# A change to a kernel

A Trainium2 kernel in Tile. Each change is traced through the code before it is run; then its result is given, and at the end why.

## The inputs

From the reference program:

~~~python
kernel_name = 'mk_recurrent_d2_jaxref_r4_4bec4d'
~~~

The reference program's inputs, by name, type and shape:

~~~text
L0_attn_out: float32 [4, 1024, 256]
L0_attn_W_write: float32 [256, 256]
L0_attn_W_read: float32 [256, 256]
L0_attn_W_alpha: float32 [2, 256]
L0_attn_W_beta: float32 [2, 256]
L0_attn_A_log: float32 [2]
L0_attn_dt_bias: float32 [2]
L0_ffn_Wr1: float32 [256, 64]
L0_ffn_br1: float32 [64]
L0_ffn_Wr2: float32 [64, 8]
L0_ffn_br2: float32 [8]
L0_ffn_Ws1: float32 [256, 1024]
L0_ffn_bs1: float32 [1024]
L0_ffn_Ws2: float32 [1024, 256]
L0_ffn_bs2: float32 [256]
L0_ffn_We1: float32 [8, 256, 1024]
L0_ffn_be1: float32 [8, 1024]
L0_ffn_We2: float32 [8, 1024, 256]
L0_ffn_be2: float32 [8, 256]
L1_attn_in_proj_w: float32 [1024, 256]
L1_attn_conv_w: float32 [512, 1, 4]
L1_attn_conv_b: float32 [512]
L1_attn_x_proj_w: float32 [48, 512]
L1_attn_dt_proj_w: float32 [512, 16]
L1_attn_dt_proj_b: float32 [512]
L1_attn_A_log: float32 [512, 16]
L1_attn_D_skip: float32 [512]
L1_attn_out_proj_w: float32 [256, 512]
L1_ffn_w1_w: float32 [1024, 256]
L1_ffn_w1_s: float32 [1024]
L1_ffn_w2_w: float32 [1024, 256]
L1_ffn_w2_s: float32 [1024]
L1_ffn_h1_w: float32 [1024, 1024]
L1_ffn_h1_s: float32 [1024]
L1_ffn_h2_w: float32 [1024, 1024]
L1_ffn_h2_s: float32 [1024]
L1_ffn_w3_w: float32 [256, 1024]
L1_ffn_w3_s: float32 [256]
~~~

## The kernel

This version passes the check below. Parts that the changes do not touch are left out, as marked.

~~~python
from contextlib import ExitStack, contextmanager
from itertools import chain
from types import SimpleNamespace
import concourse.bass as bass
from concourse import mybir
from concourse._compat import with_exitstack
F32 = mybir.dt.float32
F32R = mybir.dt.float32r
I32 = mybir.dt.int32
AF = mybir.ActivationFunctionType
ALU = mybir.AluOpType
AX = mybir.AxisListType
PSUM = bass.MemoryType.PSUM
DRAM = bass.MemoryType.DRAM
P = 128
B, T, D = 4, 1024, 256
NT = B * T // P
NC = T // P
H = 2
E = 8
FF = 1024
NF = FF // P
DI = 512
NCH = DI // P
NS = 16
BLK = 512
NBLK = B * T // BLK
TPB = BLK // P
LN_EPS = 1e-5
MASKED = -1e30
def rsqrt_cols(nc, pool, out, v, n):
    t = pool.tile([P, n], F32, tag="rsq", name="rsq")
    i = out.bitcast(I32)
    nc.vector.tensor_scalar(i, v.bitcast(I32), 1, None, ALU.logical_shift_right)
    nc.vector.tensor_scalar(i, i, -1, 0x5F3759DF, ALU.mult, ALU.add)
    for _ in range(4):
        nc.vector.tensor_tensor(t, out, out, ALU.mult)
        nc.vector.scalar_tensor_tensor(t, t, -0.5, v, ALU.mult, ALU.mult)
        nc.vector.scalar_tensor_tensor(out, t, 1.5, out, ALU.add, ALU.mult)
def layernorm(nc, pool, x, n):
    st = pool.tile([P, n, 6], F32, tag="lnst", name="lnst")
    mv = pool.tile([P, n, 2], F32, tag="lnmv", name="lnmv")
    ve = pool.tile([P, n], F32, tag="lnve", name="lnve")
    r = pool.tile([P, n], F32, tag="lnr", name="lnr")
# ... lines 45 to 63 left out
    yield nc.scalar.activation(m, m, AF.Ln, bias=1.0)
# ... lines 65 to 67 left out
    def __init__(self, tc, n):
        self.tc, self.now = tc, None
        self.next = [tc.cur_priority + i * 1000000 for i in range(n)]
    @contextmanager
    def __call__(self, n):
        tc, outer = self.tc, self.now
        if outer is not None:
            self.next[outer] = tc.cur_priority
        tc.cur_priority, self.now = self.next[n], n
        yield
        self.next[n], self.now = tc.cur_priority, outer
        tc.cur_priority = max(self.next) if outer is None else self.next[outer]
def over(ap, axis, n):
    ap = ap.unsqueeze(axis)
    shape = list(ap.shape)
    shape[axis] = n
    return ap.to_broadcast(shape)
PIECES = ("ew0", "ew1", "ew2", "ew3")
TS = 256
NTL = 2 * B * T // TS + E - 1
SB = 32
GC = 2
NQ = B * T // TS
def split(nc, pool, shape, src, tag, bufs=None):
    t = pool.tile([P, 2, *shape], F32R, tag=tag, name=tag, bufs=bufs)
    nc.scalar.copy(t[:, 0], src)
    nc.vector.tensor_tensor(t[:, 1], src, t[:, 0].bitcast(F32), ALU.subtract)
    return t
def split_weight(nc, pool, src, hi, lo=None, start=None):
    w = pool.tile([P, FF], F32, tag="pw", name="pw", bufs=1)
# ... lines 98 to 100 left out
    h = pool.tile([P, FF], F32R, tag="ph", name="ph", bufs=1)
    nc.scalar.copy(h, w)
    nc.sync.dma_start(out=hi, in_=h.bitcast(F32))
    r = pool.tile([P, FF], F32R, tag="pl", name="pl", bufs=1)
# ... lines 105 to 108 left out
def products(nc, out, terms):
    n = len(terms)
    for i, (l, r) in enumerate(terms):
        last = nc.tensor.matmul(out=out, lhsT=l, rhs=r, start=i == 0, stop=i == n - 1)
    return last
def after(tc, ins, first):
    tc.add_manual_dep(
        ins.ins, first.ins.name,
        mybir.DependencyInfo(mybir.DependencyClass.Sync, mybir.DependencyReason.DATA),
        reason="order",
    )
class Layer0:
    def __init__(self, tc, a, const, dram):
        self.tc, self.nc, self.a, self.const = tc, tc.nc, a, const
        rows = lambda name, n=B * T: dram.tile([n, D], F32, tag=name, name=name)
        self.xnd, self.vd, self.sd, self.shd = rows("xnd"), rows("vd"), rows("sd"), rows("shd")
        self.xTd = dram.tile([NBLK, 2, P, 2, BLK], F32, tag="xTd", name="xTd")
        self.cd = dram.tile([2, NT * H, P], F32, tag="cd", name="cd")
        self.ktd = dram.tile([NT, H, P, P], F32, tag="ktd", name="ktd")
        self.xyd = dram.tile([NT, 2 * H, P, SB], F32, tag="xyd", name="xyd")
        self.xs, self.ys = rows("xs", NTL * TS), rows("ys", NTL * TS)
    def pools(self, ctx):
        tc, nc, a = self.tc, self.nc, self.a
        pool = lambda name, bufs, **k: ctx.enter_context(tc.tile_pool(name=name, bufs=bufs, **k))
# ... lines 133 to 135 left out
        def ld(name, shape, src):
            t = keep.tile(shape, F32, tag=name, name=name)
            nc.scalar.dma_start(out=t, in_=src)
            return t
# ... lines 140 to 143 left out
        self.steps = ld("steps", [P, NQ + NTL + 1], a["steps"])
        self.ones = keep.tile([P, P], F32, tag="ones", name="ones")
        nc.gpsimd.memset(self.ones, 1.0)
        col = lambda n: keep.tile([P, NT, H], F32, tag=n, name="col")
# ... lines 148 to 150 left out
        self.wab = cp.tile([P, 2, NT], F32, tag="wab", name="wab")
        self.pos = cp.tile([P, 2, NT], I32, tag="pos", name="pos")
        self.eid = keep.tile([P, NTL], I32, tag="eid", name="eid")
        self.psa = pool("psa", 4, space=PSUM)
        self.psm = pool("psm", 1, space=PSUM)
    def ps(self, shape):
        return self.psa.tile(shape, F32, tag="att", name="att")
    def stage_a(self):
        nc, ident, a, tc = self.nc, self.const["ident"], self.a, self.tc
        flat = lambda c: c.rearrange("p t h -> p (t h)")
        with ExitStack() as ctx:
            sp, s1 = (ctx.enter_context(tc.tile_pool(name=n, bufs=b)) for n, b in (("sa2", 2), ("sa1", 1)))
            zero = s1.tile([P, 3 * D], F32, name="zero")
# ... lines 164 to 166 left out
            ss = s1.tile([P, NT * H], F32, name="ss")
            ab = s1.tile([P, NT, 4], F32, name="ab")
            lg = self.psm.tile([P, NT, E], F32, tag="pt", name="lg")
            for k in range(NBLK):
                t0 = k * TPB
                rows = lambda d: d[bass.ds(t0 * P, BLK), :].rearrange("(t p) d -> p t d", p=P)
                x = sp.tile([P, TPB, D], F32, tag="x", name="x", bufs=3)
# ... lines 174 to 176 left out
                sq = sp.tile([P, TPB * H, P], F32, tag="sq", name="sq", bufs=1)
# ... lines 178 to 200 left out
                hr = sp.tile([64, BLK], F32, tag="hr", name="hr")
# ... lines 202 to 207 left out
                for t in range(TPB):
# ... lines 209 to 213 left out
                    vt = sp.tile([P, D], F32, tag="vt", name="vt")
# ... lines 215 to 225 left out
            z = s1.tile([P, NT, H], F32, name="z")
            nc.vector.tensor_tensor(z, ab[:, :, 2:4], over(self.hb[:, 0:2], 1, NT), ALU.add)
            dt = s1.tile([P, NT, H], F32, name="dt")
            me = [s1.tile([P, NT, H], F32, name=n) for n in ("m", "e")]
            for _ in softplus(nc, nc.gpsimd, me.pop, me.pop(), dt, z, 0.0):
                pass
            na = s1.tile([P, H], F32, name="na")
# ... lines 233 to 242 left out
            ecum = s1.tile([P, NT, H], F32, name="ecum")
# ... lines 244 to 246 left out
            for i, m in enumerate((self.cum, ecum)):
                nc.tensor.transpose(ct[:, i, :], flat(m), ident)
            cr = s1.tile([NT * H, 2, P], F32, name="cr")
            nc.vector.tensor_copy(cr, ct)
            nc.sync.dma_start(out=self.cd.rearrange("w r k -> r w k"), in_=cr)
            self.route(s1, sp, lg)
    def split_input(self, keep, pool, src, n, tag):
        w = pool.tile([P, 2, n], F32, tag="w_" + tag, name="w", bufs=1)
        self.nc.scalar.dma_start(out=w, in_=src.rearrange("(c p) e -> p c e", p=P))
        return split(self.nc, keep, [2, n], w, tag)
    def route(self, s1, sp, lg):
        nc = self.nc
        big = lambda name: s1.tile([P, NT, E], F32, name=name)
        gt, cnt, pos, own = big("gt"), big("cnt"), big("pos"), big("own")
        r = s1.tile([P, NT], F32, name="r")
        nc.vector.tensor_tensor(gt, lg, over(self.hb[:, 4 : 4 + E], 1, NT), ALU.add)
        nc.vector.tensor_reduce(r, gt, AX.X, ALU.max)
        nc.vector.tensor_tensor(gt, gt, over(r, 2, E), ALU.subtract)
        nc.scalar.activation(gt, gt, AF.Exp)
# ... lines 266 to 269 left out
        for b in range(NBLK):
            gb = gt[:, bass.ts(b, TPB), :]
            gj, gi = over(gb, 2, E), over(gb, 3, E)
            above = sp.tile([P, TPB, E, E], F32, tag="above", name="above")
            tied = sp.tile([P, TPB, E, E], F32, tag="tied", name="tied")
# ... lines 275 to 287 left out
        strict = s1.tile([P, P], F32, name="strict")
        nc.vector.tensor_tensor(strict, self.masks[:, 0, :], self.const["ident"], ALU.subtract)
        nc.tensor.matmul(out=pp[:, 0, :], lhsT=strict, rhs=cf, start=True, stop=True)
        nc.tensor.matmul(out=pp[:, 1, :], lhsT=self.ones, rhs=cf, start=True, stop=True)
        upto = s1.tile([P, E, NT], F32, name="upto")
        tot = pp[:, 1, :].rearrange("p (t e) -> p e t", e=E)
# ... lines 294 to 300 left out
        more = s1.tile([P, E, NQ], F32, name="more")
        nc.vector.tensor_tensor(
            more, over(upto[:, :, NT - 1], 2, NQ), over(self.steps[:, 0:NQ], 1, E), ALU.is_gt
        )
        nt, end = s1.tile([P, E], F32, name="nt"), s1.tile([P, E], F32, name="end")
        nc.vector.tensor_reduce(nt, more, AX.X, ALU.add)
        nc.vector.tensor_tensor_scan(end, self.ones[:, 0:E], nt, 0.0, ALU.mult, ALU.add)
        first = s1.tile([P, E], F32, name="first")
# ... lines 309 to 312 left out
        ab = s1.tile([P, 2, NT], F32, name="pab")
        nc.vector.tensor_tensor(own, pos, cnt, ALU.mult)
        nc.vector.tensor_reduce(ab[:, 1, :], own, AX.X, ALU.max)
        nc.vector.tensor_scalar(cnt, cnt, -float(NTL * TS), float(NTL * TS), ALU.mult, ALU.add)
        nc.vector.tensor_tensor(own, own, cnt, ALU.add)
# ... lines 318 to 324 left out
        past = s1.tile([P, NTL, E - 1], F32, name="past")
        nc.vector.tensor_tensor(
            past, over(end[:, 0 : E - 1], 1, NTL), over(self.steps[:, NQ : NQ + NTL], 2, E - 1), ALU.is_le
        )
        ei = s1.tile([P, NTL], F32, name="ei")
        nc.vector.tensor_reduce(ei, past, AX.X, ALU.add)
        nc.vector.tensor_scalar(ei, ei, float(P), self.steps[:, NQ + NTL :], ALU.mult, ALU.add)
        nc.vector.tensor_copy(self.eid, ei)
    def scatter(self):
        nc, tc = self.nc, self.tc
        self.scattered = []
        for t in range(0, NT, 2):
            x = self.w2.tile([P, 2, D], F32, tag="xg", name="xg")
# ... lines 338 to 340 left out
            for j in range(2):
                for i in range(2):
# ... lines 343 to 348 left out
                    )
                    tc.declare_no_dep(ins.ins, group="scatter", reason="rows of their own")
                    tc.add_to_no_dep_group("scatter", ins.ins)
                    self.scattered.append(ins)
    def expert(self, weights, xT, out):
# ... lines 354 to 357 left out
        for f0 in range(0, NF, 2):
            ph = self.psm.tile([P, 2, TS], F32, tag="ph", name="ph", bufs=2)
            h = self.w3.tile([P, 2, TS], F32, tag="h", name="h")
# ... lines 361 to 368 left out
        po = self.psm.tile([P, 2, D], F32, tag="po", name="po")
# ... lines 370 to 374 left out
        y = self.w2.tile([P, 2, D], F32, tag="y", name="y")
        nc.vector.tensor_tensor(y, po, over(b2, 1, 2), ALU.add)
        return nc.sync.dma_start(out=out.rearrange("(t p) d -> p t d", p=P), in_=y)
    def weights(self, load):
        nc, parts = self.nc, []
        for n, eng in zip(PIECES, (nc.vector, nc.gpsimd, nc.vector, nc.gpsimd)):
            src = self.a[n]
            raw = self.wt.tile([P, src.shape[1]], F32, tag="raw", name="raw")
            load(raw, src)
            if n == PIECES[0]:
                bias = self.w2.tile([P, NF + D], F32, tag="bias", name="bias")
                nc.scalar.copy(bias, raw[:, FF:])
            hi = self.wh.tile([P, FF], F32R, tag="hi", name="hi")
            lo = self.wh.tile([P, FF], F32R, tag="lo", name="lo")
            nc.scalar.copy(hi, raw[:, 0:FF])
            eng.tensor_tensor(lo, raw[:, 0:FF], hi.bitcast(F32), ALU.subtract)
            parts.append((hi, lo))
        view = lambda ts, n: [[t.rearrange("p (n m) -> p n m", n=n) for t in two] for two in ts]
        return view(parts[:2], 2), bias[:, 0:NF], view(parts[2:], NF // 2), bias[:, NF:]
    def shared(self):
        nc = self.nc
        w = self.weights(lambda t, src: nc.sync.dma_start(out=t, in_=src[E * P :, :]))
        for i in range(B * T // TS):
            xT = self.w2.tile([P, 2, 2, TS], F32R, tag="xt", name="xT")
            k, j = i // (BLK // TS), i % (BLK // TS)
            for v in range(2):
                nc.sync.dma_start(
                    out=xT[:, v].bitcast(F32), in_=self.xTd[k, v, :, :, bass.ts(j, TS)]
                )
            self.expert(w, xT, self.shd[bass.ts(i, TS), :])
    def tiles(self):
        nc, ident = self.nc, self.const["ident"]
        for i in range(NTL):
            w = self.weights(lambda t, src: nc.gpsimd.indirect_dma_start(
                out=t, out_offset=None, in_=src,
                in_offset=bass.IndirectOffsetOnAxis(ap=self.eid[:, i : i + 1], axis=0),
            ))
            x = self.w2.tile([P, 2, D], F32, tag="xg", name="xg")
            ins = nc.sync.dma_start(
                out=x, in_=self.xs[bass.ts(i, TS), :].rearrange("(t p) d -> p t d", p=P)
            )
            for one in self.scattered:
                after(self.tc, ins, one)
            pt = self.psm.tile([P, 2, TS], F32, tag="pt", name="pt")
            for d in range(2):
                for j in range(2):
                    nc.tensor.transpose(pt[:, d, bass.ts(j, P)], x[:, j, bass.ts(d, P)], ident)
            self.expert(w, split(nc, self.w2, [2, TS], pt, "xt"), self.ys[bass.ts(i, TS), :])
    def delta_pools(self, ctx):
        pool = lambda name, bufs: ctx.enter_context(self.tc.tile_pool(name=name, bufs=bufs))
        self.d1, self.d2, self.dk = pool("d1", 1), pool("d2", 2), pool("dk", 2 * GC * B)
        self.carry, self.S = [None] * B, [None] * B
        self.low = []
        for i in range(2):
            t = self.d1.tile([P, H, P], F32, tag=f"low{i}", name="low")
            self.nc.gpsimd.memset(t, 0.0)
            self.low.append(t)
        self.kept = {}
    def keys(self, c):
        nc, ident = self.nc, self.const["ident"]
        d1, d2, dk = self.d1, self.d2, self.dk
        dec = d1.tile([P, B, H, P], F32, tag="dec", name="dec")
        rows = self.cd[0].rearrange("(b c h) k -> c b (h k)", b=B, h=H)[c]
        nc.sync.dma_start(out=dec.rearrange("p b h k -> p b (h k)"), in_=rows.partition_broadcast(P))
        for b in range(B):
            for h in range(H):
                nc.vector.scalar_tensor_tensor(
                    dec[:, b, h, :], dec[:, b, h, :], self.cum[:, b * NC + c, h : h + 1],
                    self.masks[:, 1, :], ALU.subtract, ALU.min,
                )
        nc.scalar.activation(dec, dec, AF.Exp)
        for b in range(B):
            t = b * NC + c
            x = d2.tile([P, H, P], F32, tag="x", name="x")
            nc.sync.dma_start(out=x.rearrange("p h k -> p (h k)"), in_=self.xnd[bass.ts(t, P), :])
            nc.vector.tensor_tensor(x, x, over(self.rn[:, t, :], 2, P), ALU.mult)
            kT = dk.tile([P, H, P + 1], F32, tag="kT", name="kT")
            if c == 0:
                nc.gpsimd.memset(kT[:, :, 0:1], 0.0)
            else:
                nc.gpsimd.tensor_copy(kT[:, :, 0:1], self.carry[b])
            pt = self.ps([P, H, P])
            for h in range(H):
                nc.tensor.transpose(pt[:, h, :], x[:, h, :], ident)
            nc.vector.tensor_copy(kT[:, :, 1 : P + 1], pt)
            self.carry[b] = d2.tile([P, H, 1], F32, tag=f"carry{b}", name="carry")
            nc.gpsimd.tensor_copy(self.carry[b], kT[:, :, P : P + 1])
            pg = self.ps([P, H, P + 1])
            for h in range(H):
                nc.tensor.matmul(
                    out=pg[:, h, :], lhsT=kT[:, h, 0:P], rhs=kT[:, h, :], start=True, stop=True
                )
            KT = d2.tile([P, H, P], F32, tag="KT", name="KT")
            for h in range(H):
                nc.vector.scalar_tensor_tensor(
                    KT[:, h, :], pg[:, h, 0:P], self.beta[:, t, h : h + 1], dec[:, b, h, :],
                    ALU.mult, ALU.mult,
                )
            nc.sync.dma_start(out=self.ktd[c * B + b].rearrange("h j i -> j h i"), in_=KT)
            IT = dk.tile([P, H, P], F32, tag="IT", name="IT")
            nc.vector.tensor_tensor(IT, pg[:, :, 1 : P + 1], dec[:, b], ALU.mult)
            self.kept[b, c] = kT, IT
    def solve(self, c0):
        nc, d1 = self.nc, self.d1
        n = GC * B * H
        q = P // SB
        mats = slice(c0 * B, (c0 + GC) * B)
        kt = self.ktd[mats].rearrange("t h j i -> (t h) j i")
        K = d1.tile([q * n, SB, SB], F32, tag="sk", name="sk")
        X = d1.tile([q * n, SB, SB], F32, tag="sx", name="sx")
        tmp = d1.tile([q * n, SB * SB // 4], F32, tag="stt", name="stt")
        for i in range(q):
            nc.sync.dma_start(
                out=K[bass.ts(i, n)], in_=kt[:, bass.ts(i, SB), bass.ts(i, SB)]
            )
        nc.vector.tensor_scalar(X.rearrange("p i j -> p j i"), K, -1.0, None, ALU.mult)
        nc.vector.memset(X.rearrange("p i j -> p (i j)")[:, 0 :: SB + 1], 1.0)
        for k in range(1, SB - 1):
            m = SB - 1 - k
            t = tmp[:, 0 : m * k].rearrange("p (i j) -> p i j", j=k)
            nc.vector.tensor_tensor(
                t, over(K[:, k, k + 1 :], 2, k), over(X[:, k, 0:k], 1, m), ALU.mult
            )
            nc.vector.tensor_tensor(X[:, k + 1 :, 0:k], X[:, k + 1 :, 0:k], t, ALU.subtract)
        nc.scalar.copy(K, X.rearrange("p i j -> p j i"))
        for w, t in enumerate((X, K)):
            dst = self.xyd[mats, w * H : (w + 1) * H].rearrange("t h (q i) j -> q t h (i j)", q=q)
            for i in range(q):
                nc.sync.dma_start(out=dst[i], in_=t[bass.ts(i, n)].rearrange("p i j -> p (i j)"))
    def delta(self, b, c):
        nc, ident = self.nc, self.const["ident"]
        d1, d2 = self.d1, self.d2
        t = b * NC + c
        kT, IT = self.kept.pop((b, c))
        rows = bass.ts(t, P)
        sc = lambda col, h: col[:, t, h : h + 1]
        v = d2.tile([P, H, P], F32, tag="v", name="v")
        nc.scalar.dma_start(out=v.rearrange("p h k -> p (h k)"), in_=self.vd[rows, :])
        KT = d2.tile([P, H, P], F32, tag="KT2", name="KT2")
        nc.sync.dma_start(out=KT, in_=self.ktd[c * B + b].rearrange("h j i -> j h i"))
        q = P // SB
        blocks = d2.tile([P, 2 * H, SB], F32, tag="blocks", name="blocks")
        nc.sync.dma_start(out=blocks, in_=self.xyd[c * B + b].rearrange("w p j -> p w j"))
        xy = d2.tile([P, 2 * H, P], F32, tag="xy", name="xy")
        own = self.masks[:, 3, E * E : E * E + q]
        nc.gpsimd.tensor_tensor(
            xy.rearrange("p w (q j) -> p w q j", q=q), over(blocks, 2, q),
            own.unsqueeze(1).unsqueeze(3).to_broadcast([P, 2 * H, q, SB]), ALU.mult,
        )
        cols = lambda m, i: m.rearrange("p w (n two j) -> p w n two j", two=2, j=SB)[:, :, :, i, :]
        low = self.low[t % 2]
        pk = self.ps([P, H, 2, SB])
        for h in range(H):
            nc.tensor.matmul(
                out=pk[:, h], lhsT=KT[:, h, :], rhs=cols(xy, 0)[:, h], start=True, stop=True
            )
        nc.vector.tensor_tensor(
            cols(low, 0), pk, cols(over(self.masks[:, 2, :], 1, H), 0), ALU.mult
        )
        pp = self.ps([P, 2, H, 2, SB])
        for h in range(H):
            nc.tensor.matmul(
                out=pp[:, 0, h], lhsT=xy[:, H + h, :], rhs=cols(low, 0)[:, h], start=True, stop=True
            )
            nc.tensor.matmul(
                out=pp[:, 1, h], lhsT=low[:, h, :], rhs=cols(xy, 1)[:, H + h], start=True, stop=True
            )
        for i in range(2):
            part = cols(xy[:, i * H : (i + 1) * H], i)
            nc.vector.tensor_tensor(part, part, pp[:, i], ALU.subtract)
        hp = P // 2
        pk = self.ps([P, H, hp])
        for h in range(H):
            nc.tensor.matmul(out=pk[:, h, :], lhsT=KT[:, h, :], rhs=xy[:, h, 0:hp], start=True, stop=True)
        last = d2.tile([P, H, hp], F32, tag="last", name="last")
        nc.scalar.copy(last[hp:], pk[hp:])
        pp = self.ps([hp, H, hp])
        for h in range(H):
            nc.tensor.matmul(
                out=pp[:, h, :], lhsT=last[hp:, h, :], rhs=xy[hp:, H + h, hp:], start=True, stop=True
            )
        corner = xy[0:hp, H:, hp:]
        nc.vector.tensor_tensor(corner, corner, pp, ALU.subtract)
        S = self.S[b]
        if c > 0:
            pr = self.ps([P, H, P])
            for h in range(H):
                nc.tensor.matmul(out=pr[:, h, :], lhsT=kT[:, h, 0:P], rhs=S[:, h, :], start=True, stop=True)
            for h in range(H):
                nc.vector.scalar_tensor_tensor(
                    v[:, h, :], pr[:, h, :], sc(self.necum, h), v[:, h, :], ALU.mult, ALU.add
                )
        pn = self.ps([P, H, P])
        for h in range(H):
            nc.tensor.matmul(out=pn[:, h, :], lhsT=xy[:, H + h, :], rhs=v[:, h, :], start=True, stop=True)
        vn = d2.tile([P, H, P], F32, tag="vn", name="vn")
        for h in range(H):
            nc.scalar.activation(vn[:, h, :], pn[:, h, :], AF.Copy, scale=sc(self.beta, h))
        if c < NC - 1:
            pw = self.ps([P, H, P])
            for h in range(H):
                nc.tensor.transpose(pw[:, h, :], kT[:, h, 0:P], ident)
            wkp = d2.tile([P, H, P], F32, tag="wkp", name="wkp")
            for h in range(H):
                nc.scalar.activation(wkp[:, h, :], pw[:, h, :], AF.Copy, scale=sc(self.etail, h))
        po = self.ps([P, H, P])
        if c > 0:
            rkd = d2.tile([P, H, P], F32, tag="rkd", name="rkd")
# ... lines 583 to 585 left out
            )
            nc.gpsimd.tensor_tensor(rkd, rkd, kT[:, :, 1 : P + 1], ALU.mult)
        for h in range(H):
            if c > 0:
                nc.tensor.matmul(out=po[:, h, :], lhsT=S[:, h, :], rhs=rkd[:, h, :], start=True, stop=False)
            nc.tensor.matmul(out=po[:, h, :], lhsT=vn[:, h, :], rhs=IT[:, h, :], start=c == 0, stop=True)
        oT = d2.tile([P, H, P], F32, tag="oT", name="oT")
        nc.scalar.copy(oT, po)
        pq = self.ps([P, D])
# ... lines 595 to 598 left out
        xr = d2.tile([P, D], F32, tag="xr", name="xr")
        nc.scalar.dma_start(out=xr, in_=self.xnd[rows, :])
        nc.vector.tensor_tensor(xr, pq, xr, ALU.add)
        nc.sync.dma_start(out=self.sd[rows, :], in_=xr)
        if c < NC - 1:
            pu = self.ps([P, H, P])
            for h in range(H):
                nc.tensor.matmul(out=pu[:, h, :], lhsT=wkp[:, h, :], rhs=vn[:, h, :], start=True, stop=True)
            if c == 0:
                self.S[b] = d1.tile([P, H, P], F32, tag=f"S{b}", name="S")
                nc.vector.tensor_copy(self.S[b], pu)
            else:
                for h in range(H):
                    nc.vector.scalar_tensor_tensor(
                        S[:, h, :], S[:, h, :], sc(self.etot, h), pu[:, h, :], ALU.mult, ALU.add
                    )
    def deltas(self):
        for c0 in range(0, NC + GC, GC):
            if c0 < NC:
                for c in range(c0, c0 + GC):
                    self.keys(c)
                self.solve(c0)
            for c in range(max(c0 - GC, 0), c0):
                for b in range(B):
                    self.delta(b, c)
NWT = 22
NWS = 3
FFN_STEPS = 25
FRONT_STEPS = 30
LANES = (5, 3, 4, 6)
FT = 4
AB = 2
BCB = 2
ACTB = 2
NACT = 11
STB = 4
WST = 3
UB = 4
XC = 3
YPE = 2
U_POOL = (0, 1, 2, 4, 6)
U_LAST = (0, 1, 2, 3, 4, 5, 6, 7)
S_LAST = 8
W1C, W2C, H1C, H2C, W3C, INC, OPC = 0, 2, 4, 12, 20, 22, 24
class Layer1:
    def __init__(self, tc, a, x1d, out, const, dram, lane, l0):
        self.tc, self.nc, self.a, self.x1d, self.out, self.const = tc, tc.nc, a, x1d, out, const
        self.lane, self.l0 = lane, l0
        self.wd = dram.tile([NWT + 2 * NWS, P, FF], F32, tag="wd", name="wd")
        self.s1d = dram.tile([B * T, D], F32, tag="s1d", name="s1d")
    def prepare(self, pool):
        nc = self.nc
        start = lambda ins: after(self.tc, ins, self.l0.scattered[-1])
        self.inexact = self.const["pool"].tile([P, 1], F32, tag="inexact", name="inexact")
        worst = pool.tile([P, NWT], F32, tag="worst", name="worst", bufs=1)
        for i in range(NWT, NWT + NWS):
            split_weight(nc, pool, self.a["wl1"][i], self.wd[i], self.wd[i + NWS], start)
        for i in range(NWT):
            lo = split_weight(nc, pool, self.a["wl1"][i], self.wd[i], None, start)
            nc.vector.tensor_reduce(
                worst[:, i : i + 1], lo, AX.X, ALU.max, apply_absolute_value=True
            )
        nc.vector.tensor_reduce(self.inexact, worst, AX.X, ALU.max)
    def pools(self, ctx):
        tc, nc, a = self.tc, self.nc, self.a
        pool = lambda name, bufs, **k: ctx.enter_context(tc.tile_pool(name=name, bufs=bufs, **k))
        self.keep = keep = pool("keep1", 1)
        ld = lambda name, shape, src: (
            (t := keep.tile(shape, F32, tag=name, name="ld")), nc.scalar.dma_start(out=t, in_=src)
# ... lines 668 to 676 left out
        self.na = keep.tile([P, NCH, NS], F32, tag="na", name="na")
        nc.scalar.activation(self.na.rearrange("p c s -> p (c s)"), par[:, 28:92], AF.Exp)
        nc.vector.tensor_scalar(self.na, self.na, -1.0, None, ALU.mult)
        self.sc = par[:, 92:124].rearrange("p (m f) -> p m f", f=NF)
        self.dd = keep.tile([P, YPE, P], F32, tag="dd", name="dd")
        for c in range(YPE):
            nc.vector.tensor_scalar(
                self.dd[:, c, :], self.const["ident"], self.ds[:, c : c + 1], None, ALU.mult
            )
        self.hist = keep.tile([P, NCH, 3], F32, tag="hist", name="hist")
        self.state = keep.tile([P, NCH, NS], F32, tag="state", name="state")
# ... lines 688 to 690 left out
        self.psx = pool("psx", 2, space=PSUM)
        self.rows = pool("rows", 2, space=DRAM)
    def split(self, keep, name, src, shape):
        nc = self.nc
        w = self.m1.tile(shape, F32, tag="y", name="w")
        nc.scalar.dma_start(out=w, in_=src)
        hi = keep.tile(shape, F32R, tag=name + "h", name="hi")
        lo = keep.tile(shape, F32R, tag=name + "l", name="lo")
        nc.scalar.copy(hi, w)
        nc.vector.tensor_tensor(lo, w, hi.bitcast(F32), ALU.subtract)
        return hi, lo
    def dt_weights(self, keep):
        nc = self.nc
        w = self.m1.tile([48, DI], F32, tag="y", name="w")
        nc.scalar.dma_start(out=w, in_=self.a["dtp"])
        st = keep.tile([48, DI], F32R, tag="dtp", name="dtp")
        nc.scalar.copy(st, w)
        hi = self.m1.tile([48, DI], F32R, tag="xh", name="hi")
        nc.scalar.copy(hi, w)
        lo = self.m1.tile([48, DI], F32R, tag="xl", name="lo")
        nc.vector.tensor_tensor(lo, w, hi.bitcast(F32), ALU.subtract)
        nc.sync.dma_start(out=st[16:32, :].bitcast(F32), in_=lo[16:32, :].bitcast(F32))
        return st
    def weight(self, i, pool=None):
        w = (pool or self.wst).tile([P, FF], F32R, tag="w", name="w")
        self.nc.sync.dma_start(out=w.bitcast(F32), in_=self.wd[i])
        return w
    def halves(self, pool=None):
        t = (pool or self.act).tile(
            [P, 2, BLK], F32R, tag="act", name="act", bufs=ACTB if pool else None
        )
        return t[:, 0, :], t[:, 1, :]
    def px(self, shape):
        return self.psx.tile(shape, F32, tag="px", name="px")
    def in_proj(self, half, xh, xl):
        wh, wl = self.weight(INC + half, self.wmb), self.weight(INC + NWS + half, self.wmb)
        wh, wl = (w.rearrange("p (c e) -> p c e", c=2) for w in (wh, wl))
        for c in range(NCH):
            pp = self.px([P, BLK])
            cs = bass.ts(c, P)
            last = products(self.nc, pp, [
                (w[:, d, cs], x[:, d, :]) for d in range(2) for w, x in ((wh, xh), (wh, xl), (wl, xh))
            ])
            yield pp, last
    def tokens(self, d, k, t, n):
        return d[bass.ds((k * TPB + t) * P, n * P), :].rearrange("(t p) d -> p t d", p=P)
    def two(self, k, tag):
        if k > 0:
            return self.m1.tile([P, 2, D], F32, tag=tag, name=tag)
        t = self.m0.tile([P, BLK + 4], F32, tag="xc", name=tag, bufs=XC)
        return t[:, 0:BLK].rearrange("p (t d) -> p t d", t=2)
    def spare(self, k):
        return self.nc.gpsimd if k > 0 else self.nc.vector
    def gather(self, k):
        nc, l0 = self.nc, self.l0
        gs = self.m1.tile([P, TPB, D], F32, tag="fg", name="fg")
# ... lines 747 to 764 left out
    def parts(self, b):
        b.xh, b.xl = (self.m1.tile([P, 2, BLK], F32R, tag=n, name=n) for n in ("xh", "xl"))
    def norm(self, k, gs, b):
        nc, m1, l0, ident = self.nc, self.m1, self.l0, self.const["ident"]
        for t in range(0, TPB, 2):
            s, x = self.two(k, "fr"), self.two(k, "fx")
# ... lines 771 to 782 left out
            for d in range(2):
                for i in range(2):
                    nc.tensor.transpose(pt[:, d, bass.ts(i, P)], x[:, i, bass.ts(d, P)], ident)
            if k == 0:
                cols = bass.ds(t * P, 2 * P)
# ... lines 788 to 799 left out
    def start(self, k, b, acts, waits):
# ... lines 801 to 803 left out
        if k > 0:
            self.parts(b)
            for v, t in enumerate((b.xh, b.xl)):
                nc.sync.dma_start(out=t.bitcast(F32), in_=self.l0.xTd[k, v])
        y = b.y = m1.tile([P, NCH, BLK], F32, tag="y", name="y")
        for c, (pp, _) in enumerate(self.in_proj(0, b.xh, b.xl)):
            xc = self.m0.tile([P, BLK + 4], F32, tag="xc", name="xc", bufs=XC)
# ... lines 811 to 825 left out
        b.szd = self.rows.tile([NCH, P, BLK], F32, tag="szd", name="szd")
        run, sz, src = [], [], []
        for c, (pp, last) in enumerate(self.in_proj(1, b.xh, b.xl)):
            sz.append(self.m0.tile([P, BLK], F32, tag="st", name="sz", bufs=STB))
# ... lines 830 to 836 left out
        for i in range(NCH):
            cv = y[:, i, :]
            run.append(nc.scalar.activation(cv, cv, AF.Silu, bias=self.cb[:, i : i + 1]))
        for one in waits:
            after(self.tc, run[0], one)
        run += [one() for one in acts]
# ... lines 843 to 845 left out
        for one in run[1:]:
            after(self.tc, one, run[0])
        yield
    def project(self, k, b):
# ... lines 850 to 862 left out
        ds = self.m0.tile([48, BLK], F32R, tag="xc", name="ds", bufs=XC)
        nc.scalar.copy(ds, pd[0:48, :])
        nc.vector.tensor_tensor(ds[32:48, :], pd[32:48, :], ds[32:48, :].bitcast(F32), ALU.subtract)
        xd = self.m0.tile([96, BLK], F32, tag="xc", name="xd", bufs=XC)
        nc.scalar.copy(xd[64:96, :], pd[64:96, :])
        b.xdd = self.rows.tile([2 * NS, BLK], F32, tag="xdd", name="xdd")
        nc.sync.dma_start(out=b.xdd, in_=xd[64:96, :])
        yield
        dt = b.dt = self.md.tile([P, NCH, BLK], F32, tag="dt", name="dt")
        dtx = b.dtx = self.md.tile([P, NCH, BLK], F32, tag="dtx", name="dtx")
        e = lambda: self.m0.tile([P, BLK], F32, tag="xc", name="e", bufs=XC)
# ... lines 874 to 887 left out
        for one in parts:
# ... lines 889 to 893 left out
    def states(self, k, b):
        nc, m2 = self.nc, self.m2
        first = k % (T // BLK) == 0
        b.yp = [self.psy.tile([P, BLK], F32, tag=f"y{c}", name="yp") for c in range(YPE)]
# ... lines 898 to 900 left out
        b.acc = m2.tile([P, NCH - YPE, BLK], F32, tag="acc", name="acc")
# ... lines 902 to 911 left out
        pair = lambda tag, n: m2.tile([P, 2, BLK], F32, tag=tag, name=tag, bufs=n)
        for s in range(NS):
            bc = m2.tile([P, 2, 1, BLK], F32, tag="bc", name="bc", bufs=BCB)
# ... lines 915 to 945 left out
    def gated(self, b):
        nc = self.nc
        b.yg = self.m1.tile([P, YPE, BLK], F32, tag="yg", name="yg")
        for c in range(NCH):
# ... lines 950 to 953 left out
            else:
                sz = self.m0.tile([P, BLK], F32, tag="st", name="sz", bufs=STB)
# ... lines 956 to 962 left out
    def end(self, k, b, g):
        nc, m2 = self.nc, self.m2
        wh, wl = self.weight(OPC, self.wmb), self.weight(OPC + NWS, self.wmb)
        for t in range(0, TPB, 2):
            pp = self.px([P, 2, D])
            for j in range(2):
                yhl = self.m0.tile([P, 2, NCH, P], F32R, tag="act", name="yhl", bufs=ACTB)
# ... lines 970 to 982 left out
            st = self.m0.tile([P, 2, D], F32, tag="st", name="st", bufs=STB)
            nc.scalar.copy(st, pp)
            nc.scalar.dma_start(out=self.tokens(self.s1d, k, t, 2), in_=st)
            xt = self.m1.tile([P, 2, D], F32, tag="fx", name="xt")
# ... lines 987 to 991 left out
    def pf(self):
        return self.psf.tile([P, BLK], F32, tag="pf", name="pf")
    def tmp(self):
        return self.m2.tile([P, BLK], F32, tag="ft", name="ft", bufs=FT)
    def together(self, acts, last):
        for i in acts:
            after(self.tc, i, last)
    def parted(self, t):
        hi, lo = self.halves()
        self.nc.scalar.copy(hi, t)
        self.nc.vector.tensor_tensor(lo, t, hi.bitcast(F32), ALU.subtract)
        return hi, lo
    def ffn(self, b):
# ... lines 1005 to 1057 left out
        b.gd = self.rows.tile([2, P, 2, D], F32, tag="gd", name="gd")
# ... lines 1059 to 1097 left out
    def gate(self, b):
        g = self.m1.tile([P, TPB, D], F32, tag="gd", name="gd")
        return g, self.nc.scalar.dma_start(
            out=g.rearrange("p (u t) d -> p u t d", u=2), in_=b.gd.rearrange("u p t d -> p u t d")
        )
    def run(self):
        nc = self.nc
        blocks = [SimpleNamespace() for _ in range(NBLK)]
        def advance(lane, g):
            with self.lane(lane):
                return next(g, True)
        def begin():
            gs, _ = yield from self.gather(0)
            nc.scalar.activation(gs, gs, AF.Silu)
            self.parts(blocks[0])
            yield from self.norm(0, gs, blocks[0])
            yield from self.start(0, blocks[0], [], [])
            yield from self.project(0, blocks[0])
            gs, _ = yield from self.gather(1)
            nc.scalar.activation(gs, gs, AF.Silu)
            yield from self.norm(1, gs, None)
        def finish():
            yield from self.gated(blocks[-1])
            g, _ = self.gate(blocks[-1])
            nc.scalar.activation(g, g, AF.Silu)
            yield from self.end(NBLK - 1, blocks[-1], g)
        def drain(lane, g):
            while not advance(lane, g):
                pass
# ... lines 1127 to 1144 left out
class General:
    def __init__(self, tc, a, l1, const):
        self.tc, self.nc, self.a, self.l1, self.const = tc, tc.nc, a, l1, const
    def needed(self, ctx):
        tc, nc = self.tc, self.nc
        pool = ctx.enter_context(tc.tile_pool(name="gflag", bufs=1))
        psum = ctx.enter_context(tc.tile_pool(name="gps", bufs=1, space=PSUM))
        one = pool.tile([P, 1], F32, tag="one", name="one")
        nc.gpsimd.memset(one, 1.0)
        some = pool.tile([P, 1], F32, tag="some", name="some")
        nc.vector.tensor_scalar(some, self.l1.inexact, 0.0, None, ALU.is_gt)
        p = psum.tile([1, 1], F32, tag="p", name="p")
        nc.tensor.matmul(out=p, lhsT=some, rhs=one, start=True, stop=True)
        n = pool.tile([1, 1], I32, tag="n", name="n")
        nc.vector.tensor_copy(n, p)
        return nc.values_load(n[0:1, 0:1], min_val=0, max_val=P)
    def run(self):
        tc, nc, a, ident = self.tc, self.nc, self.a, self.const["ident"]
        with ExitStack() as ctx:
            pool = lambda name, bufs, **k: ctx.enter_context(tc.tile_pool(name=name, bufs=bufs, **k))
            one, two, act = pool("g1", 1), pool("g2", 2), pool("gact", 2)
            psum = pool("gpsum", 4, space=PSUM)
            ps = lambda: psum.tile([P, BLK], F32, tag="ps", name="ps")
            par = one.tile([P, 32], F32, tag="par", name="gpar")
            nc.sync.dma_start(out=par, in_=a["par"][:, 92:124])
            sc = par.rearrange("p (m f) -> p m f", f=NF)
            w3s = one.tile([P, D], F32, tag="w3s", name="gw3s")
            nc.sync.dma_start(out=w3s, in_=a["w3s"])
            w = one.tile([P, NWT, FF], F32, tag="w", name="gw")
            for i in range(NWT):
                nc.sync.dma_start(out=w[:, i, :], in_=a["wl1"][i])
            def wide(base, per, f, xs):
                p, n = ps(), len(xs)
                c = w[:, base + f // per, :].rearrange("p (c e) -> p c e", c=n)
                products(nc, p, [(c[:, d, bass.ts(f % per, P)], xs[d]) for d in range(n)])
                return p
            for k in range(NBLK):
                rows = lambda d: d[bass.ts(k, BLK), :].rearrange("(t p) d -> p t d", p=P)
                x1 = two.tile([P, TPB, D], F32, tag="x1", name="gx1")
                nc.sync.dma_start(out=x1, in_=rows(self.l1.x1d))
                x = two.tile([P, TPB, D], F32, tag="x", name="gx")
                nc.vector.tensor_copy(x, x1)
                layernorm(nc, two, x, TPB)
                xT = two.tile([P, 2, BLK], F32, tag="xT", name="gxT")
# ... lines 1189 to 1194 left out
                h = act.tile([P, NF, BLK], F32, tag="h", name="gh")
# ... lines 1196 to 1203 left out
                for i, base in ((2, H1C), (3, H2C)):
                    nxt = act.tile([P, NF, BLK], F32, tag="h", name="gh")
# ... lines 1206 to 1211 left out
                s = two.tile([P, TPB, D], F32, tag="s", name="gs")
                nc.sync.dma_start(out=s, in_=rows(self.l1.s1d))
                for t in range(TPB):
# ... lines 1215 to 1219 left out
                    g = two.tile([P, D], F32, tag="g", name="gg")
# ... lines 1221 to 1226 left out
def two_layers(ctx: ExitStack, tc, a, out):
    nc = tc.nc
    cpool = ctx.enter_context(tc.tile_pool(name="const", bufs=1))
    ident = cpool.tile([P, P], F32, tag="ident", name="ident")
    nc.sync.dma_start(out=ident, in_=a["ident"])
    const = {"ident": ident, "pool": cpool}
    dpool = ctx.enter_context(tc.tile_pool(name="scratch", bufs=1, space=DRAM))
    x1d = dpool.tile([B * T, D], F32, tag="x1d", name="x1d")
# ... lines 1235 to 1237 left out
    with ExitStack() as c0:
        with lane(0):
            l0.pools(c0)
        prep = c0.enter_context(tc.tile_pool(name="prep", bufs=2))
# ... lines 1242 to 1262 left out
def shape_constants():
    import numpy as np
    i, j = np.arange(P)[:, None], np.arange(P)[None, :]
    m = np.zeros((P, 4, P), np.float32)
    m[:, 0] = i <= j
    m[:, 1] = np.where(j > i, 0.0, MASKED)
    m[:, 2] = (i // (2 * SB) == j // (2 * SB)) & (i // SB % 2 == 1) & (j // SB % 2 == 0)
    r = np.arange(E)
    m[:, 3, : E * E] = (r[None, :] < r[:, None]).reshape(-1)
    m[:, 3, E * E : E * E + P // SB] = i // SB == np.arange(P // SB)[None, :]
    return m
def expert_rows(g, f0):
    import numpy as np
    al = lambda k, n: np.concatenate([g[f0 + k + "e" + n], g[f0 + k + "s" + n][None]])
    w1 = al("W", "1").reshape(E + 1, 2, P, 2, FF // 2).transpose(3, 0, 2, 1, 4)
    w2 = al("W", "2").reshape(E + 1, 2, NF // 2, P, D).transpose(1, 0, 3, 2, 4)
    b1 = al("b", "1").reshape(E + 1, NF, P).transpose(0, 2, 1)
    b2 = np.broadcast_to(al("b", "2")[:, None], (E + 1, P, D))
    w = [v.reshape((E + 1) * P, FF) for v in (*w1, *w2)]
    b = np.concatenate([b1, b2], 2).reshape((E + 1) * P, NF + D)
    return dict(zip(PIECES, [np.concatenate([w[0], b], 1), *w[1:]]))
def weights1(g, l1, f1):
    import numpy as np
    def chunks(w, n):
        k, m = w.shape
        return w.reshape(k // P, P, n, m // n).transpose(2, 1, 0, 3).reshape(n, P, -1)
    def rows(w):
        return w.reshape(-1, 4, P, D).transpose(0, 2, 1, 3).reshape(-1, P, FF)
    return np.concatenate(
# ... lines 1292 to 1297 left out
def x_proj_rows(w):
    import numpy as np
    w = np.concatenate([w[0:NS]] * 3 + [np.zeros((NS, w.shape[1]), w.dtype), w[NS:]])
    return w.reshape(-1, NCH, P).transpose(2, 1, 0).reshape(P, -1)
# ... lines 1302 to 1347 left out
def kernel(**inputs):
# ... lines 1349 to 1353 left out
    a = {
        n[3:]: nc.dram_tensor(n, v.shape, mybir.dt.from_np(v.dtype), kind="ExternalInput").ap()
        for n, v in arrays.items()
    }
    out = nc.dram_tensor("out_x", (B * T, D), F32, kind="ExternalOutput").ap()
# ... lines 1359 to 1363 left out
~~~

## The check

Each version is built for the chip and then run in the instruction-level simulator with its race detector on. The run must end, and the outputs must be finite and agree with the reference within bounds. A version can fail by a data race, a semaphore race, a deadlock, NaN or inf, wrong values, a read of memory that it has not written, or a refusal by the build. The simulator fills memory that was never written with NaN and refuses most reads of bytes that still belong to an earlier tile. Tile gives a tile its slot at its first write; tiles of one tag take their slots in the order in which the code first writes them, while other ready work may be reordered; a deadlock over slots is found when the kernel is built. The race detector takes semaphore waits and drains, with what follows from them, as order. Queue order serves between TensorE's matmuls and transposes, except in the row-tile case below; on another engine it does not order a compute instruction's write after an earlier compute instruction's read, whatever the distance. It also counts as data races, when nothing orders them, two engines on one PSUM bank and 32-partition quadrant, reads included; two matmuls from different row tiles of one tiling mode into one bank and quadrant; and two Pool instructions in which different Q7 cores both read or both write the same 16 partitions, the cores being counted from each operand's start partition. A wait on an engine's compute instruction covers its earlier compute instructions. Most reads of SBUF or PSUM bytes last written under another tensor's name are refused, padding included.

## Change 1, to the kernel above

~~~diff
--- before.py
+++ after.py
@@ -429,7 +429,7 @@
             t = self.d1.tile([P, H, P], F32, tag=f"low{i}", name="low")
             self.nc.gpsimd.memset(t, 0.0)
             self.low.append(t)
-        self.kept = {}
+        self.kept, self.inverses = {}, {}
     def keys(self, c):
         nc, ident = self.nc, self.const["ident"]
         d1, d2, dk = self.d1, self.d2, self.dk
@@ -501,15 +501,9 @@
             dst = self.xyd[mats, w * H : (w + 1) * H].rearrange("t h (q i) j -> q t h (i j)", q=q)
             for i in range(q):
                 nc.sync.dma_start(out=dst[i], in_=t[bass.ts(i, n)].rearrange("p i j -> p (i j)"))
-    def delta(self, b, c):
-        nc, ident = self.nc, self.const["ident"]
-        d1, d2 = self.d1, self.d2
+    def inverse(self, b, c):
+        nc, d2 = self.nc, self.d2
         t = b * NC + c
-        kT, IT = self.kept.pop((b, c))
-        rows = bass.ts(t, P)
-        sc = lambda col, h: col[:, t, h : h + 1]
-        v = d2.tile([P, H, P], F32, tag="v", name="v")
-        nc.scalar.dma_start(out=v.rearrange("p h k -> p (h k)"), in_=self.vd[rows, :])
         KT = d2.tile([P, H, P], F32, tag="KT2", name="KT2")
         nc.sync.dma_start(out=KT, in_=self.ktd[c * B + b].rearrange("h j i -> j h i"))
         q = P // SB
@@ -521,6 +515,8 @@
             xy.rearrange("p w (q j) -> p w q j", q=q), over(blocks, 2, q),
             own.unsqueeze(1).unsqueeze(3).to_broadcast([P, 2 * H, q, SB]), ALU.mult,
         )
+        self.inverses[b, c] = xy
+        yield
         cols = lambda m, i: m.rearrange("p w (n two j) -> p w n two j", two=2, j=SB)[:, :, :, i, :]
         low = self.low[t % 2]
         pk = self.ps([P, H, 2, SB])
@@ -531,6 +527,7 @@
         nc.vector.tensor_tensor(
             cols(low, 0), pk, cols(over(self.masks[:, 2, :], 1, H), 0), ALU.mult
         )
+        yield
         pp = self.ps([P, 2, H, 2, SB])
         for h in range(H):
             nc.tensor.matmul(
@@ -542,12 +539,14 @@
         for i in range(2):
             part = cols(xy[:, i * H : (i + 1) * H], i)
             nc.vector.tensor_tensor(part, part, pp[:, i], ALU.subtract)
+        yield
         hp = P // 2
         pk = self.ps([P, H, hp])
         for h in range(H):
             nc.tensor.matmul(out=pk[:, h, :], lhsT=KT[:, h, :], rhs=xy[:, h, 0:hp], start=True, stop=True)
         last = d2.tile([P, H, hp], F32, tag="last", name="last")
         nc.scalar.copy(last[hp:], pk[hp:])
+        yield
         pp = self.ps([hp, H, hp])
         for h in range(H):
             nc.tensor.matmul(
@@ -555,6 +554,17 @@
             )
         corner = xy[0:hp, H:, hp:]
         nc.vector.tensor_tensor(corner, corner, pp, ALU.subtract)
+        yield
+    def delta(self, b, c):
+        nc, ident = self.nc, self.const["ident"]
+        d1, d2 = self.d1, self.d2
+        t = b * NC + c
+        kT, IT = self.kept.pop((b, c))
+        xy = self.inverses.pop((b, c))
+        rows = bass.ts(t, P)
+        sc = lambda col, h: col[:, t, h : h + 1]
+        v = d2.tile([P, H, P], F32, tag="v", name="v")
+        nc.scalar.dma_start(out=v.rearrange("p h k -> p (h k)"), in_=self.vd[rows, :])
         S = self.S[b]
         if c > 0:
             pr = self.ps([P, H, P])
@@ -564,12 +574,14 @@
                 nc.vector.scalar_tensor_tensor(
                     v[:, h, :], pr[:, h, :], sc(self.necum, h), v[:, h, :], ALU.mult, ALU.add
                 )
+        yield
         pn = self.ps([P, H, P])
         for h in range(H):
             nc.tensor.matmul(out=pn[:, h, :], lhsT=xy[:, H + h, :], rhs=v[:, h, :], start=True, stop=True)
         vn = d2.tile([P, H, P], F32, tag="vn", name="vn")
         for h in range(H):
             nc.scalar.activation(vn[:, h, :], pn[:, h, :], AF.Copy, scale=sc(self.beta, h))
+        yield
         if c < NC - 1:
             pw = self.ps([P, H, P])
             for h in range(H):
@@ -577,6 +589,7 @@
             wkp = d2.tile([P, H, P], F32, tag="wkp", name="wkp")
             for h in range(H):
                 nc.scalar.activation(wkp[:, h, :], pw[:, h, :], AF.Copy, scale=sc(self.etail, h))
+        yield
         po = self.ps([P, H, P])
         if c > 0:
             rkd = d2.tile([P, H, P], F32, tag="rkd", name="rkd")
@@ -591,6 +604,7 @@
             nc.tensor.matmul(out=po[:, h, :], lhsT=vn[:, h, :], rhs=IT[:, h, :], start=c == 0, stop=True)
         oT = d2.tile([P, H, P], F32, tag="oT", name="oT")
         nc.scalar.copy(oT, po)
+        yield
         pq = self.ps([P, D])
         for h in range(H):
             nc.tensor.matmul(
@@ -600,6 +614,7 @@
         nc.scalar.dma_start(out=xr, in_=self.xnd[rows, :])
         nc.vector.tensor_tensor(xr, pq, xr, ALU.add)
         nc.sync.dma_start(out=self.sd[rows, :], in_=xr)
+        yield
         if c < NC - 1:
             pu = self.ps([P, H, P])
             for h in range(H):
@@ -612,7 +627,9 @@
                     nc.vector.scalar_tensor_tensor(
                         S[:, h, :], S[:, h, :], sc(self.etot, h), pu[:, h, :], ALU.mult, ALU.add
                     )
+        yield
     def deltas(self):
+        one = iter(())
         for c0 in range(0, NC + GC, GC):
             if c0 < NC:
                 for c in range(c0, c0 + GC):
@@ -620,7 +637,13 @@
                 self.solve(c0)
             for c in range(max(c0 - GC, 0), c0):
                 for b in range(B):
-                    self.delta(b, c)
+                    self.aside(self.inverse(b, c), one)
+                    one = self.delta(b, c)
+        self.aside(iter(()), one)
+    @staticmethod
+    def aside(*steps):
+        while steps:
+            steps = [one for one in steps if next(one, True) is None]
 NWT = 22
 NWS = 3
 FFN_STEPS = 25
~~~

### Trace

1. The hunks, in diff order.
 - `delta_pools`: `self.kept, self.inverses = {}, {}`; a Python dict only, no buffer.
 - The head of `delta` becomes `inverse(b, c)`. It keeps the KT2, blocks and xy tiles (d2, 2 slots each). The `kept.pop`, `v` and `vd` load leave this place.
 - After xy's Pool multiply: `self.inverses[b, c] = xy` and a `yield`. Four more yields follow, after the `low` product, the diagonal subtracts, the `last` copy and the corner subtract.
 - A new `delta(b, c)` generator pops kT, IT and xy, loads `v`, and continues with S, pr, pn, vn, pw, wkp, po, oT, pq, xr and pu, with yields between. It uses tag `att` (psa, 4 slots), the d2 tags, and reads dk tiles.
 - `deltas`: `one = iter(())`; each trip runs `self.aside(self.inverse(b, c), one)` and then sets `one = self.delta(b, c)`. A last `self.aside(iter(()), one)` follows the loop.
 - `aside`: round-robin over the generators.

2. Generator mechanics. `steps = [one for one in steps if next(one, True) is None]`: a bare `yield` returns None and the generator stays; exhaustion returns True and it is dropped. `iter(())` is dropped at once. `*steps` starts as a tuple and becomes a list, both fine for `while steps`. Calling `self.delta(b, c)` runs nothing, so `self.kept.pop((b, c))` happens at the next `aside`. `self.inverses[b, c]` is set in the first segment of `inverse(b, c)`, one `aside` before delta pops it. No KeyError arises.

3. First trips by hand. NC = 8, GC = 2, B = 4, so c0 takes 0, 2, 4, 6, 8.
 - c0 = 0: keys(0), keys(1), solve(0); `range(0, 0)` is empty.
 - c0 = 2: keys(2), keys(3), solve(2); then c = 0, 1. The trips are inverse(0,0) alone; inverse(1,0) beside delta(0,0); and so on to inverse(3,1) beside delta(2,1). After the loop `one` is delta(3,1), not started.
 - c0 = 4: keys(4), keys(5), solve(4) are emitted first. Only then does inverse(0,2) beside delta(3,1) come.

4. Do two xy slots suffice? inverse N writes its xy while delta N-1 reads its own, and delta N-2 has been emitted whole. Two are live at a time. KT2, blocks and `last` live only within `inverse`; v, vn, wkp, rkd, oT and xr only within `delta`. The order on these tags holds, including across the group boundary, since keys uses other d2 tags (x, KT, carry).

5. Do the 4 `att` slots suffice under the interleaving? Each segment consumes its own PSUM tile before its yield: pk before the yield after `cols(low, 0)`, pp before the next, po before oT's yield, pu before the last. No `att` tile is held across a yield, so the interleaving itself causes no shortage.

6. `low = self.low[t % 2]` with t = 8b + c: within one c all four b share a parity, so successive inverses share a low tile. inverse N's reads are emitted before inverse N+1's writes, and the tiles carry that dependence. The upper blocks stay zero from the memset. This closes on `cols(low, 0)` being the only target.

7. S: delta(b, c) sets or updates `self.S[b]`; delta(b, c+1) starts four trips later, after delta(b, c) has been run out. `S = self.S[b]` is read at its first step, so the value is the right one.

8. The dk pool is `pool("dk", 2 * GC * B)`, which is 16 slots for tag `kT` and 16 for `IT`. Who holds them at c0 = 4? Tiles are numbered in code order: c = 0 takes 1 to 4, c = 1 takes 5 to 8, c = 2 and 3 take 9 to 16, c = 4 takes 17 to 20, c = 5 takes 21 to 24. Before keys(4), the deltas for tiles 1 to 7 have been emitted, and tile 8 belongs to (3,1), whose delta has not. keys(4) and the first three b of keys(5) write tiles 17 to 23 in the slots of 1 to 7. Tile 24, the kT of (3,5), is a seventeenth: live are tile 8, tiles 9 to 16 (c = 2, 3, whose deltas come later still) and 17 to 23 (whose deltas come later again), which is 1 + 8 + 7 = 16.

9. Can that wait be met by reordering? Tile 24 is first written by `nc.gpsimd.tensor_copy(kT[:, :, 0:1], self.carry[b])`. Its slot needs tile 8 released, which needs delta(3,1)'s readers done: `lhsT=kT[:, h, 0:P], rhs=S[:, h, :]` into pr, the pw transposes, and the multiply of `rkd` by `kT[:, :, 1 : P + 1]`. Those instructions do not read tile 24, so other ready work could in principle be moved ahead of it. The question is whether they need something ordered behind tile 24.

10. They do. pr is `self.ps([P, H, P])`, tag `att`. keys(5) at b = 3 takes `pg = self.ps([P, H, P + 1])` from the same tag, earlier in the code. Tiles of one tag are first written in code order, so pr's first write must come after pg's. pg's first write is the matmul `lhsT=kT[:, h, 0:P], rhs=kT[:, h, :]`, which reads tile 24 and so needs it written.

11. The cycle: tile 24's first write waits for the release of tile 8; tile 8 waits for the pr matmul of delta(3,1); pr waits for pg of (3,5) to be first written; pg waits for tile 24. An `att` slot being free makes no difference, as it is the order of first writes that binds. In the earlier form all eight deltas of a group came before the next keys, so 16 slots were exactly enough; the one deferred delta takes that margin away. `IT` has the same count: its 16 slots were exactly enough too.

12. Could a different candidate free a kT slot? Tiles 9 to 16 are read by deltas of c = 2 and 3, whose pr tiles are also `att` tiles behind pg of (3,5). Tiles 17 to 23 likewise. None is available. Lane priorities are partly left out, but they do not alter the order of first writes in a tag.

13. Remaining places. The end: `self.aside(iter(()), one)` finishes delta(3,7), so no output rows of `sd` are missed. Operands are the former ones: Pool's xy multiply stays in SBUF, DVE ops read at most one PSUM tensor. No SBUF tile is added. Nothing here fails earlier.

14. Weighing: the slot cycle at c0 = 4, b = 3 of keys(5) holds on every schedule that keeps the order within a tag, and it would be met while the kernel is built, before any data could be wrong. The forecast is a deadlock over the slots of `kT`.

Verdict before the run: it deadlocks (chance of passing: 4 in 100).

### Result

The version deadlocked.

~~~text
DeadlockException: Deadlock detected!
Tile v_3127 (needed by I-3128, InstDMACopy from kernel.py::567) is waiting for a slot of tag 'v' (without tag= or offset=, a tile's tag is its name) of pool 'd2' (bufs=2); all of that tag's slots are held by v_2993, v_3060.
Tile xy_3058 (needed by I-3059, InstTensorTensor from kernel.py::514) is waiting for a slot of tag 'xy' (without tag= or offset=, a tile's tag is its name) of pool 'd2' (bufs=2); all of that tag's slots are held by xy_2664, xy_2991.
Tile blocks_3190 (needed by I-3191, InstDMACopy from kernel.py::511) is waiting for a slot of tag 'blocks' (without tag= or offset=, a tile's tag is its name) of pool 'd2' (bufs=2); all of that tag's slots are held by blocks_3056, blocks_3123.
Tile KT2_3121 (needed by I-3122, InstDMACopy from kernel.py::508) is waiting for a slot of tag 'KT2' (without tag= or offset=, a tile's tag is its name) of pool 'd2' (bufs=2); all of that tag's slots are held by KT2_2987, KT2_3054.
Tile rkd_3163 (needed by I-3164, InstDMACopy from kernel.py::597) is waiting for a slot of tag 'rkd' (without tag= or offset=, a tile's tag is its name) of pool 'd2' (bufs=2); all of that tag's slots are held by rkd_3029, rkd_3096.
Tile xr_3179 (needed by I-3180, InstDMACopy from kernel.py::614) is waiting for a slot of tag 'xr' (without tag= or offset=, a tile's tag is its name) of pool 'd2' (bufs=2); all of that tag's slots are held by xr_3045, xr_3112.
Tile kT_2892 (needed by I-2893, InstTensorCopy from kernel.py::455) is waiting for a slot of tag 'kT' (without tag= or offset=, a tile's tag is its name) of pool 'dk' (bufs=16); all of that tag's slots are held by kT_1917, kT_2026, kT_2046, kT_2066, kT_2086, kT_2117, kT_2137, kT_2157, kT_2177, kT_2741, kT_2761, kT_2781, kT_2801, kT_2832, kT_2852, kT_2872.
[cut]
~~~

## Trying a fix

Steps 8 to 11 found it: `kT_2892` is tile 24, `kT_1917` tile 8, `kT_2026` to `kT_2177` tiles 9 to 16, and `kT_2741` to `kT_2872` tiles 17 to 23. The deferred delta must end before the next group's keys. The message is cut after this line.

~~~diff
--- before.py
+++ after.py
@@ -640,5 +640,5 @@
                     self.aside(self.inverse(b, c), one)
                     one = self.delta(b, c)
-        self.aside(iter(()), one)
+            self.aside(iter(()), one)
     @staticmethod
     def aside(*steps):
~~~

Each group now ends with its last delta emitted whole, so keys(4) and keys(5) find eight `kT` and eight `IT` slots whose readers all come earlier; the count stays at 16. A generator already exhausted is dropped at the next `aside`. No tile is added, and within a group inverse and delta still alternate, with two `xy` tiles live. What remains is a race hidden by the interleaving, which the tile dependences should cover. Chance of passing: 94 in 100.

The patched version passed the check.

The patched version passed, so the drain at each group's end cures the fault; it was not run on a chip. It gives up the overlap of inverse(0, c) with the deferred delta at three group boundaries. At the last of these no keys follow, so the cycle did not call for it there. "The deferred delta must end before the next group's keys" is too strong: coming before the kT of the group's last keys, (3,5) here, suffices.

## Why change 1 failed

The rule, from the check's text: tiles of one tag are first written in the order of the code, so a free `att` slot does not let a late delta's `pr` pass an earlier `pg`. The printed message names no `att` tile, so that link rests on the code. The `d2` waits follow from the stalled deltas and inverses, whose `att` tiles also come after that `pg`. Before the change, `self.delta(b, c)` ran whole inside its group, so `2 * GC * B` slots were exactly enough when the next keys came.

On a chip. The build stops while the instructions are being ordered, so no program exists and nothing reaches a chip.

The trace in hindsight. The forecast was right. Step 8 decided it with its count, and steps 9 to 11 add why reordering cannot help: the tensor copy into kT is the waiting instruction, as printed, while the `att` order is argued from the code. The result settles the doubt in step 9. The patched version supports steps 2 and 4 to 7, since it keeps the same generators, `low`, `S` and two `xy` slots, though it no longer carries a delta across a group boundary. Step 12 sets the left-out lane priorities aside and needs nothing from them.

To carry over. When a change defers a consumer, by a generator or otherwise, recount at each group boundary the tiles still unread when the next group's producers are emitted, against the pool's bufs. Then check whether the late consumer's own tiles share a tag with those producers, which fixes it behind them.
